# A change to a kernel

A Trainium2 kernel in raw Bass. Each change is traced through the code before it is run; then its result is given, and at the end why.

## The inputs

From the reference program:

~~~python
kernel_name = 'mk_macaron_d1_jaxref_r2_974712'
_drawn_inputs = setup_inputs
def setup_inputs(seed: int=0):
    np.random.seed(seed)
    _w = jnp.asarray
    def _L0_attn_setup():
        import jax, jax.numpy as jnp
        import numpy as np
        B, S, DIM, H = (2, 1024, 512, 16)
        D = DIM // H
        def _xavier(key, shape):
            a = float(np.sqrt(6.0 / (shape[0] + shape[1])))
            return jax.random.uniform(key, shape, minval=-a, maxval=a, dtype=jnp.float32)
        def _split_heads(t):
            b, s, _ = t.shape
            return t.reshape(b, s, H, D).transpose(0, 2, 1, 3).reshape(b * H, s, D)
        key = jax.random.key(seed)
        ks = jax.random.split(key, 8)
        x = jax.random.normal(ks[0], (B, S, DIM), dtype=jnp.float32)
        Wq = _xavier(ks[1], (DIM, DIM))
        Wk = _xavier(ks[2], (DIM, DIM))
        Wv = _xavier(ks[3], (DIM, DIM))
        Wo = _xavier(ks[4], (DIM, DIM))
        bq = jax.random.normal(ks[5], (DIM,), dtype=jnp.float32) * 0.02
        bk = jax.random.normal(ks[6], (DIM,), dtype=jnp.float32) * 0.02
        bv = jax.random.normal(ks[7], (DIM,), dtype=jnp.float32) * 0.02
        bo = jnp.zeros((DIM,), dtype=jnp.float32)
        return {'x': x, 'Wq': Wq, 'bq': bq, 'Wk': Wk, 'bk': bk, 'Wv': Wv, 'bv': bv, 'Wo': Wo, 'bo': bo}
    _L0_attn_in = _L0_attn_setup()
    def _L0_ffn_setup():
        import jax, jax.numpy as jnp
        import numpy as np
        B, S, D, E, H, K = (64, 1024, 512, 32, 2048, 8)
        key = jax.random.key(seed)
        k0, k1, k2, k3 = jax.random.split(key, 4)
        x = jax.random.normal(k0, (B, S, D), jnp.float32)
        gate_w = jax.random.normal(k1, (E, D), jnp.float32) * (1.0 / np.sqrt(D))
        gate_b = jnp.zeros((E,), jnp.float32)
        w1 = jax.random.normal(k2, (E, D + 1, H), jnp.float32) * (1.0 / np.sqrt(D + 1))
        w2 = jax.random.normal(k3, (E, H + 1, D), jnp.float32) * (1.0 / np.sqrt(H + 1))
        return {'x': x, 'gate_w': gate_w, 'gate_b': gate_b, 'w1': w1, 'w2': w2}
    _L0_ffn_in = _L0_ffn_setup()
    _d = {'L0_attn_x': _L0_attn_in['x'], 'L0_attn_Wq': _L0_attn_in['Wq'], 'L0_attn_bq': _L0_attn_in['bq'], 'L0_attn_Wk': _L0_attn_in['Wk'], 'L0_attn_bk': _L0_attn_in['bk'], 'L0_attn_Wv': _L0_attn_in['Wv'], 'L0_attn_bv': _L0_attn_in['bv'], 'L0_attn_Wo': _L0_attn_in['Wo'], 'L0_attn_bo': _L0_attn_in['bo'], 'L0_ffn_gate_w': _L0_ffn_in['gate_w'], 'L0_ffn_gate_b': _L0_ffn_in['gate_b'], 'L0_ffn_w1': _L0_ffn_in['w1'], 'L0_ffn_w2': _L0_ffn_in['w2']}
    _x0 = _d['L0_attn_x']
    _d['L0_attn_x'] = jax.random.normal(jax.random.fold_in(jax.random.key(seed), 1), (8, 1024, 512), dtype=_x0.dtype)
    del _x0
    return _d
def setup_inputs(seed=0):
    import zlib
    import numpy as np
    out = dict(_drawn_inputs(seed))
    spreads = {'L0_attn_bo': (0.0, 0.1), 'L0_ffn_gate_b': (0.0, 2.0)}
    factors = {'L0_attn_bq': 64.0, 'L0_attn_bk': 64.0, 'L0_attn_bv': 2.881}
    for name, (base, spread) in spreads.items():
        noise = np.random.default_rng([zlib.crc32(name.encode()), seed]).standard_normal(out[name].shape)
        drawn = base * np.exp(spread * noise) if base else spread * noise
        out[name] = jnp.asarray(drawn.astype(out[name].dtype))
    for name, factor in factors.items():
        out[name] = (out[name] * factor).astype(out[name].dtype)
    return out
~~~

## The kernel

This version passes the check below. Parts that the changes do not touch are left out, as marked.

~~~python
import concourse.bass as bass
from concourse import mybir
from contextlib import ExitStack
class Engine:
    def __init__(self, eng):
        self.eng, self.met = eng, {}
    def wait_ge(self, sem, value):
        if value > self.met.get(id(sem), 0):
            self.eng.wait_ge(sem, value)
            self.met[id(sem)] = value
    def dma_start(self, out, in_):
        return self.eng.dma_start(out, in_)
def macaron_block(nc, x, Wq, bq, Wk, bk, Wv, bv, Wo, bo, gate_w, gate_b, w1, w2, out):
    F = mybir.dt.float32
# ... lines 15 to 18 left out
    B, S, D, E, H = 8, 1024, 512, 32, 2048
    NT = B * S // 128
    LOWEST = -3.4028234663852886e38
    EPS = 1e-5
# ... lines 23 to 31 left out
    with ctx:
# ... lines 33 to 35 left out
        big2 = ctx.enter_context(nc.sbuf_tensor("big2", [128, SIZE - CUT], F))
        base = nc.sbuf_base - 4 * SIZE
        ps = ctx.enter_context(nc.psum_tensor("ps", [128, 8, 512], F))
        def sem(name):
            return ctx.enter_context(nc.semaphore(name))
# ... lines 41 to 59 left out
        IDN, TRI = a.take(128), a.take(128)
        tri_at = a.at
        a.take(256)
        GT = a.take(128).rearrange("p (k e) -> p k e", k=4)
        BK, BO = a.take(512), a.take(512)
        sm_at = a.at
        SM = a.take(384)
# ... lines 67 to 93 left out
        WOH, WOL = (halves(f"wo{i}", xg_at + 2048 * i, 2048).rearrange("p (k n) -> p k n", k=4) for i in range(2))
        KH, KL, ATH, ATL = (halves(f"s{i}", wo_at + 512 * i, 512) for i in range(4))
        UPTO, AFTER = (halves(f"tri{i}", tri_at + 128 * i, 128) for i in range(2))
# ... lines 97 to 104 left out
        X1 = [s.take(512) for _ in range(4)]
        PB = [s.take(1536).rearrange("p (u n) -> p u n", u=3) for _ in range(2)]
        X2, AT = s.take(512), s.take(512)
        PB += [s.take(1536).rearrange("p (u n) -> p u n", u=3) for _ in range(2)]
        QT, KT = s.take(512), s.take(512)
        ST = s.take(2048).rearrange("p (r n) -> p r n", r=4)
        XT3A = [s.take(512).rearrange("p (k t) -> p k t", k=4) for _ in range(2)]
        L = [at(xs_at, 1024), s.take(1024)]
        assert s.at == 4 * SLOT
        n3 = Area(hid_at)
        NX = 13
        XN3 = [n3.take(512) for _ in range(NX)]
        KV = [n3.take(128) for _ in range(2)]
        XT3 = [n3.take(512).rearrange("p (k t) -> p k t", k=4) for _ in range(2)]
        XT3 += XT3A
        assert n3.at <= oc_at + 2048
        PR = B1
# ... lines 122 to 128 left out
        TILES = [[XLA[n // 4][:, n % 4, :] for n in range(4 * NX4)], XN3]
        XS = [at(wo_at + XW * i, XW) for i in range(11)] + [at(xs_at + XW * i, XW) for i in range(5)]
        PICK, RANK = M[0][:, 0, :], M[0][:, 1, :]
        WT = [BK[:, 32 * i:32 * i + 32] for i in range(16)]
        ST6 = [SM[:, 8 * i:8 * i + 6] for i in range(4)]
        MV = [SM[:, 32 + 4 * i:34 + 4 * i] for i in range(4)]
        VE = [SM[:, 48 + i:49 + i] for i in range(4)]
        RS = [SM[:, 52 + i:53 + i] for i in range(4)]
        NHALF = SM[:, 56:57]
        GB = SM[:, 57:58]
# ... lines 139 to 142 left out
        NM = [SM[:, 76 + i:77 + i] for i in range(2)]
        RSUM = SM[:, 74:75]
        DEN = SM[:, 80:96]
        RDEN = SM[:, 96:112]
        MVG = [SM[:, 112 + 8 * i:120 + 8 * i].rearrange("p (t m) -> p t m", m=2) for i in range(2)]
        VEG, RSG, NMG = ([SM[:, p + 4 * i:p + 4 + 4 * i] for i in range(2)] for p in (128, 136, 144))
        STD = SM[:, 160:224]
        BVT = SM[:, 224:228]
        SX2 = [SM[:, 228 + i:229 + i] for i in range(2)]
        SQ2 = [SM[:, 230 + i:231 + i] for i in range(2)]
# ... lines 153 to 156 left out
        SX1 = [SM[:, 6 + 8 * i:7 + 8 * i] for i in range(2)]
        SQ1 = [SM[:, 22 + 8 * i:23 + 8 * i] for i in range(2)]
        NG = NT // 4
        def sem(name):
            return ctx.enter_context(nc.semaphore(name))
        def sems(name, n):
            return [sem(f"{name}{i}") for i in range(n)]
        d_gw, d_bias, d_b1, d_b2 = (sem(n) for n in ("d_gw", "d_bias", "d_b1", "d_b2"))
        d_xg, d_ring, d_wst = sems("d_xg", NX4), sems("d_ring", 8), sems("d_wst", 2)
        d_xts, d_xgl, d_pst = sems("d_xts", 3), sems("d_xgl", 2), sems("d_pst", 2)
        d_os, d_ms, d_pb = sems("d_os", 2), sems("d_ms", 2), sems("d_pb", 4)
        d_x1, d_x2 = sems("d_x1", 4), sems("d_x2", 2)
        d_mt, d_pick, d_fs = sem("d_mt"), sems("d_pick", 2), sem("d_fs")
        s_rank, s_cnt, s_own, s_twt = (sem(n) for n in ("s_rank", "s_cnt", "s_own", "s_twt"))
        s_cst, s_selc, s_tri, s_gwT, s_gt, s_bk, s_ht0 = (sem(n) for n in (
            "s_cst", "s_selc", "s_tri", "s_gwT", "s_gt", "s_bk", "s_ht0"))
        s_bst4, s_bag4, s_ve4, s_std, s_rs4, s_nm4, s_norm, s_tp4, s_xt4a, s_xt4d, s_lg4, s_L4 = (sem(n) for n in (
            "s_bst4", "s_bag4", "s_ve4", "s_std", "s_rs4", "s_nm4", "s_norm", "s_tp4", "s_xt4a", "s_xt4d", "s_lg4",
            "s_L4"))
        s_top, s_exp, s_rsum, s_wt, s_mtr, s_mt, s_mtok, s_pr3, s_mend, s_mg = (
            sem(n) for n in ("s_top", "s_exp", "s_rsum", "s_wt", "s_mtr", "s_mt", "s_mtok",
                             "s_pr3", "s_mend", "s_mg"))
        s_used, s_hg, s_htT, s_ht, s_pt, s_sel, s_o = (sem(n) for n in (
            "s_used", "s_hg", "s_htT", "s_ht", "s_pt", "s_sel", "s_o"))
        s_wT, s_wth, s_wtl, s_bo, s_bo2, s_xsh, s_xsl, s_pu, s_pea, s_ped = (sem(n) for n in (
# ... lines 182 to 189 stand in the diff
            "s_kh", "s_kl", "s_after", "s_ath", "s_atl", "s_woh", "s_wol"))
        s_upto, s_pr, s_red, s_rcp, s_qn, s_kv, s_kva, s_nm = (sem(n) for n in (
            "s_upto", "s_pr", "s_red", "s_rcp", "s_qn", "s_kv", "s_kva", "s_nm"))
        s_op, s_x2, s_x2sq, s_x2ve, s_x2rs, s_x2n, s_g3T, s_xt3, s_lg3, s_L3, s_fin, s_fout = (
            sem(n) for n in ("s_op", "s_x2", "s_x2sq", "s_x2ve", "s_x2rs", "s_x2n", "s_g3T", "s_xt3", "s_lg3",
                             "s_L3", "s_fin", "s_fout"))
        def slot_of(g):
            return g % 4 if g < 4 * E else (4, 5, 6, 7, 2, 0, 1, 3)[g % 8]
        turn, turns = {}, [0] * 8
        before = {}
        for g in range(8 * E):
            before[g] = max((h for h in range(g) if slot_of(h) == slot_of(g)), default=None)
            turns[slot_of(g)] += 1
            turn[g] = turns[slot_of(g)]
        def xt4_on_dve(n):
            g, j = n // 4, n % 4
            return j == 3 or (j == 1 and g % 2 == 0)
# ... lines 207 to 214 stand in the diff
            return t.rearrange("p (g n) -> p g n", g=4)
        def batch(g, after):
            b = (g - after) // 2
            return [b] if (g - after) % 2 == 0 and 0 <= b < B else []
        def load_done(g):
            return d_xg[g % NX4], 16 * (g // NX4 + 1)
        def mm(o, l, r, start, stop):
            return nc.tensor.matmul(o, l, r, start=start, stop=stop, skip_group_check=True)
        def transpose4(k, src):
            for j in range(4):
                t = nc.tensor.transpose(ps[:, k, 128 * j:128 * j + 128], src[:, 128 * j:128 * j + 128], IDN[:, :])
            return t
        def tt(o, p, q, op):
            return nc.vector.tensor_tensor(o, p, q, op)
        def consts_pool(pool):
            n = 0
            for o, v in ((IDN, 0.0), (TRI, 1.0), (HALF, 0.5), (NHALF, -0.5), (MG[:, :, 256:280], 0.0)):
# ... lines 232 to 240 left out
            select(TRI, [[1, 128]], -1, 0, ALU.is_ge, 0.0)
# ... lines 242 to 250 left out
        def hidden_pool(pool, p):
# ... lines 252 to 255 left out
            else:
                pool.wait_ge(s_mtok, 16)
# ... lines 258 to 260 left out
        def keybias_pool(pool):
            pool.wait_ge(d_bias, 16 * 11)
            pool.wait_ge(s_rs4, NG)
            nc.gpsimd.tensor_tensor(BK, BK, BQ, ALU.add).then_inc(s_bk, 1)
        def consts_act(act):
            act.wait_ge(s_cst, 7)
            nc.scalar.copy(UPTO, TRI).then_inc(s_tri, 1)
            nc.scalar.activation(AFTER, TRI, ACT.Identity, scale=-1.0, bias=1.0).then_inc(s_tri, 1)
        def topk_max(dve, e):
            R_ = quad(e % 8)
            if e < 8:
                dve.wait_ge(s_L4, 2 * e + 2)
            else:
                dve.wait_ge(s_L3, 8 * (e - 8) + 8)
            nc.vector.max(T8[R_, :], L[e // 8][R_, :]).then_inc(s_top, 1)
        def topk_replace(dve, e):
            R_, b, m = quad(e % 8), e % 8, e // 8
            dve.wait_ge(s_top, 4 * e + 1)
            nc.vector.match_replace(M[m][R_, b // 4, :], T8[R_, :], L[e // 8][R_, :], LOWEST).then_inc(s_top, 1)
            nc.vector.tensor_scalar(NMX[R_, :], T8[R_, 0:1], -1.0, None, ALU.mult).then_inc(s_top, 1)
        def topk_mask(dve, e):
            R_, b, m = quad(e % 8), e % 8, e // 8
            W = M[m][R_, b // 4, :]
            dve.wait_ge(s_top, 4 * e + 2)
            tt(W, L[e // 8][R_, :], W, ALU.not_equal).then_inc(s_top, 1)
        def topk_exp(act, e):
            R_ = quad(e % 8)
            act.wait_ge(s_top, 4 * e + 4)
            nc.scalar.activation(L[e // 8][R_, :], L[e // 8][R_, :], ACT.Exp, bias=NMX[R_, :], accum_out=SUM[R_, :]).then_inc(s_exp, 1)
        def topk_weights(dve, e):
            R_, b, m = quad(e % 8), e % 8, e // 8
            W = M[m][R_, b // 4, :]
            dve.wait_ge(s_exp, e + 1)
            nc.vector.reciprocal(RSUM[R_, :], SUM[R_, :]).then_inc(s_rsum, 1)
            dve.wait_ge(s_rsum, e + 1)
            nc.vector.scalar_tensor_tensor(out=W, in0=L[e // 8][R_, :], scalar=RSUM[R_, :], in1=W, op0=ALU.mult,
                                           op1=ALU.mult).then_inc(s_wt, 1)
        def merge_transpose_pe(pe, e, k):
            b, m = e % 8, e // 8
            q = 32 * (b % 4)
            pe.wait_ge(s_wt, e + 1)
            for c in range(8):
                t = nc.tensor.transpose(ps[:, k, 32 * c:32 * c + 32],
                                        M[m][q:q + 32, b // 4, 128 * c:128 * c + 128], IDN[q:q + 32, q:q + 32])
            t.then_inc(s_mtr, 1)
        def merge_transpose_act(act, e, k):
            act.wait_ge(s_mtr, e + 1)
            act.wait_ge(s_mtok, e)
            if e > 8:
                act.wait_ge(d_mt, 16 * (e - 8))
            nc.scalar.copy(MT, ps[:, k, 0:256].rearrange("p (c e) -> p c e", c=8)).then_inc(s_mt, 1)
        def merge_tokens_pe(pe, e, k):
            b, m = e % 8, e // 8
            pe.wait_ge(s_mt, e + 1)
            for h in range(2):
                for c in range(4):
                    t = mm(ps[32 * c:32 * c + 32, k, :], MT[:, 4 * h + c, :],
                           TILES[m][(8 * b + 4 * h + c) % len(TILES[m])], h == 0, h == 1)
            t.then_inc(s_mtok, 1)
        def merge_tokens_act(act, e, k):
            act.wait_ge(s_mtok, e + 1)
            act.wait_ge(s_mend, e)
            nc.scalar.copy(PR3[e // 8], ps[:, k, :]).then_inc(s_pr3, 1)
        def merge_end_pe(pe, e, k):
            pe.wait_ge(s_pr3, e + 1)
            for j in range(4):
                t = nc.tensor.transpose(ps[:, k, 128 * j:128 * j + 128],
                                        PR3[e // 8].rearrange("p (c k) -> p k c", k=4)[:, j, :], IDN[:, :])
            t.then_inc(s_mend, 1)
        def merge_end_dve(dve, e, k):
            dve.wait_ge(s_mend, e + 1)
            if e >= 8:
                dve.wait_ge(s_used, 4 * E - 2)
            nc.vector.tensor_reduce(
                MG[:, :, 0:256].rearrange("p k (e b) -> p k e b", b=8)[:, :, :, e % 8],
                ps[:, k, :].rearrange("p (k q e) -> p k e q", k=4, q=4), AX.X, ALU.add).then_inc(s_mg, 1)
# ... lines 337 to 394 left out
        def gate_act(act):
            act.wait_ge(s_gwT, 1)
            nc.scalar.copy(GT, ps[:, 0, 0:128].rearrange("p (k e) -> p k e", k=4)).then_inc(s_gt, 1)
            for g in range(-2, NG + 5):
                for j in range(4):
# ... lines 400 to 406 left out
                    if 0 <= g + 1 < NG:
                        h = g + 1
                        act.wait_ge(s_nm4, h + 1)
                        nc.scalar.activation(XLA[h % NX4][:, j, :], XLA[h % NX4][:, j, :], ACT.Identity,
                                             bias=NMG[h % 2][:, j:j + 1],
                                             scale=RSG[h % 2][:, j:j + 1]).then_inc(s_norm, 1)
                if 0 <= g - 1 < NG:
# ... lines 414 to 419 left out
                    nc.scalar.activation(L[0][q:q + 32, 512 * i:512 * i + 512], ps[q:q + 32, 4, :], ACT.Identity,
                                         bias=GB[q:q + 32, :]).then_inc(s_L4, 1)
# ... lines 422 to 697 left out
        def ahead_act(act, t):
# ... lines 699 to 703 left out
            for u in range(2):
                q = 3 * t + u
                act.wait_ge(s_pu, q + 1)
                nc.scalar.activation(PST[t % 2][:, u, :], ps[:, 2 + q % 2, :], ACT.Identity,
                                     scale=STD[:, t:t + 1]).then_inc(s_pea, 1)
# ... lines 709 to 740 left out
        def outer_pe(pe, v):
# ... lines 742 to 744 left out
            for k in range(4):
                mm(ps[:, v % 2, :], OCH[h][:, k, :], WTH[u][:, k, :], k == 0, False)
                mm(ps[:, v % 2, :], OCH[h][:, k, :], WTL[u][:, k, :], False, False)
                t = mm(ps[:, v % 2, :], OCL[h][:, k, :], WTH[u][:, k, :], False, k == 3)
            t.then_inc(s_ow, 1)
        def outer_act(act, v):
            act.wait_ge(s_ow, v + 1)
            nc.scalar.copy(OW[v], ps[:, v % 2, :]).then_inc(s_os, 1)
        def outer_sp(sp, h):
# ... lines 754 to 758 left out
            for u in range(3):
                sp.wait_ge(s_os, 3 * h + u + 1)
                for b in range(4 * h, 4 * h + 4):
                    sp.dma_start(OS[b][32 * u:32 * u + 32, :], OW[3 * h + u][quad(b), :]).then_inc(d_os[h], 16)
        def attention_sp(sp):
            def load_x1(n):
                sp.dma_start(X1[n % 4], xs[n]).then_inc(d_x1[n % 4], 16)
            def load_p(n):
                sp.wait_ge(d_pst[n % 2], 16 * (n // 2 + 1))
                sp.dma_start(PB[n % 4], pd[n]).then_inc(d_pb[n % 4], 16)
# ... lines 769 to 785 left out
            for n in range(-2, NT + 2):
                if 4 <= n + 3 < NT:
                    sp.wait_ge(s_x2, n)
                    load_x1(n + 3)
                if 0 <= n - 1 < NT:
                    sp.wait_ge(s_x2, n)
                    sp.dma_start(x2s[n - 1][:, 0:D], X2).then_inc(d_x2[(n - 1) % 2], 16)
                    sp.dma_start(outs[n - 1], X2).then_inc(d_x2[(n - 1) % 2], 16)
                if n >= 13 and (n - 13) % 8 == 0 and n < NT:
                    store_mt(sp, (n - 13) // 8)
                if 0 <= n and n + 4 < NT:
                    sp.wait_ge(s_av, n + 1)
                    load_p(n + 4)
                m = n + 2
                if 0 <= m < NT and m % 8 == 7 and m // 8 + 2 < B:
                    sp.wait_ge(s_c, m + 1)
# ... lines 802 to 806 left out
                if n == NT:
                    sp.wait_ge(s_pr, NT)
                    load_b1(sp)
            sp.wait_ge(s_av, NT)
            sp.wait_ge(s_op, NT)
            load_chunk(sp, 4 * E + 3)
            load_chunk(sp, 4 * E + 4)
            sp.wait_ge(s_x2, NT)
            load_chunk(sp, 4 * E + 5)
            sp.wait_ge(s_x2n, NT)
            sp.wait_ge(d_x2[0], 32 * (NT // 2))
            sp.wait_ge(d_x2[1], 32 * (NT // 2))
            load_chunk(sp, 4 * E + 6)
            sp.wait_ge(s_lg3, NT // 4)
            sp.wait_ge(s_wt, 16)
            load_chunk(sp, 4 * E + 7)
            store_mt(sp, 7)
            sp.wait_ge(s_mg, 16)
# ... lines 825 to 856 stand in the diff
                    for g in range(4):
                        for r in range(4):
                            at_ = 128 * g + 32 * r
# ... lines 860 to 904 stand in the diff
                    pe.wait_ge(d_os[b // 4], 16 * 16)
                    for u in range(4):
# ... lines 907 to 947 stand in the diff
            nc.scalar.copy(WOH, WO).then_inc(s_woh, 1)
            for v in range(6):
# ... lines 950 to 974 stand in the diff
                    act.wait_ge(s_wol, 1)
# ... lines 976 to 1061 stand in the diff
                    else:
                        nc.vector.tensor_copy(KV[1], ps[:, 3, 0:128]).then_inc(s_kva, 1)
                if 0 <= n - 1 < NT:
                    m = n - 1
                    dve.wait_ge(s_op, m + 1)
                    dve.wait_ge(s_x1b, m + 1)
                    if m:
                        dve.wait_ge(s_x2n, m)
# ... lines 1070 to 1133 stand in the diff
                           allow_small_or_imprecise_dtypes=True).then_inc(s_rank, 1)
            pool.wait_ge(s_rank, 1)
            nc.gpsimd.memset(EARLIER, 1.0).then_inc(s_rank, 1)
            pool.wait_ge(s_rank, 2)
            nc.gpsimd.affine_select(out=EARLIER, in_=EARLIER, compare_op=ALU.is_ge, fill=0.0, base=-1,
                                    pattern=[[1, 128]], channel_multiplier=-1).then_inc(s_rank, 1)
            for q in range(3):
                pool.wait_ge(s_rank, 3 + q)
                nc.gpsimd.memset(EARLIER[32 * q:32 * q + 32, 32 * q + 32:128], 0.0).then_inc(s_rank, 1)
            for h in range(2):
                for q in range(4):
                    pool.wait_ge(s_rank, 6 + 4 * h + q)
                    nc.gpsimd.memset(ROW0[h][32 * q:32 * q + 32, :], float(S * (4 * h + q) - 1)).then_inc(s_rank, 1)
        def pick_dve(dve, h):
            dve.wait_ge(s_c, NT)
# ... lines 1149 to 1151 left out
        def rank_pe(pe, h):
            pe.wait_ge(s_rank, 14)
            pe.wait_ge(s_own, 7 * h + 1)
            for i in range(2):
                t = mm(ps[:, 2 + i, :], EARLIER, PICK[:, 512 * i:512 * i + 512], True, True)
            t.then_inc(s_cnt, 1)
        def rank_dve(dve, h):
            n = 7 * h
            dve.wait_ge(s_cnt, h + 1)
            for i in range(2):
                P_ = PICK[:, 512 * i:512 * i + 512]
                nc.vector.scalar_tensor_tensor(out=P_, in0=ps[:, 2 + i, :], scalar=0.0, in1=P_, op0=ALU.is_equal,
                                               op1=ALU.mult).then_inc(s_own, 1)
            dve.wait_ge(s_own, n + 3)
            tt(PICK, PICK, RANK, ALU.mult).then_inc(s_own, 1)
# ... lines 1167 to 1169 left out
            nc.vector.tensor_scalar(NONE, T8, 0.0, float(4 * B * S), ALU.is_equal, ALU.mult).then_inc(s_own, 1)
            dve.wait_ge(s_own, n + 6)
            nc.vector.scalar_tensor_tensor(out=IDX[:, 8 * h:8 * h + 8], in0=T8, scalar=ROW0[h], in1=NONE, op0=ALU.add,
                                           op1=ALU.add).then_inc(s_own, 1)
        def gather_pool(pool):
            pool.wait_ge(d_mt, 16 * B)
            for i in range(2):
                pool.wait_ge(d_x2[i], 32 * (NT // 2))
            pool.wait_ge(s_op, NT)
            for i in range(16):
                pool.wait_ge(s_own, 7 * (i // 8) + 7)
                nc.gpsimd.indirect_dma_start(
                    out=XS[i], out_offset=None, in_=xmd,
                    in_offset=bass.IndirectOffsetOnAxis(ap=IDX[:, i:i + 1], axis=0),
                    bounds_check=B * S - 1, oob_is_err=False).then_inc(d_pick[i // 8], 16)
        def weight_dve(dve, i):
            dve.wait_ge(d_pick[i // 8], 16 * 8)
            nc.vector.transpose(WT[i], XS[i][:, D:XW]).then_inc(s_twt, 1)
        def final_pe(pe):
            pe.wait_ge(s_twt, 16)
            for i in range(16):
# ... lines 1191 to 1193 left out
                for q in range(4):
                    R_ = slice(32 * q, 32 * q + 32)
                    t = mm(ps[R_, i % 4, :], WT[i][R_, :], O[R_, h, :], True, True)
                t.then_inc(s_fin, 1)
        def final_dve(dve):
            for i in range(16):
                dve.wait_ge(s_fin, i + 1)
                nc.vector.scalar_tensor_tensor(out=XS[i][:, 0:D], in0=ps[:, i % 4, :], scalar=0.5,
                                               in1=XS[i][:, 0:D], op0=ALU.mult, op1=ALU.add).then_inc(s_fout, 1)
        def final_pool(pool):
            for i in range(16):
                pool.wait_ge(s_fout, i + 1)
                nc.gpsimd.indirect_dma_start(
                    out=outr, out_offset=bass.IndirectOffsetOnAxis(ap=IDX[:, i:i + 1], axis=0),
                    in_=XS[i][:, 0:D], in_offset=None,
                    bounds_check=B * S - 1, oob_is_err=False).then_inc(d_fs, 16)
# ... lines 1210 to 1272 left out
~~~

## The check

Each version is built for the chip and then run in the instruction-level simulator with its race detector on. The run must end, and the outputs must be finite and agree with the reference within bounds. A version can fail by a data race, a semaphore race, a deadlock, NaN or inf, wrong values, a read of memory that it has not written, or a refusal by the build. The simulator fills memory that was never written with NaN and refuses most reads of bytes that still belong to an earlier tile.

## Change 1, to the kernel above

~~~diff
--- before.py
+++ after.py
@@ -182,8 +182,8 @@
             "s_wT", "s_wth", "s_wtl", "s_bo", "s_bo2", "s_xsh", "s_xsl", "s_pu", "s_pea", "s_ped"))
         s_oc, s_ocT, s_och, s_ocl, s_ow, s_os = (sem(n) for n in (
             "s_oc", "s_ocT", "s_och", "s_ocl", "s_ow", "s_os"))
-        s_c, s_x1, s_tk, s_tq, s_tv, s_x1sq, s_x1ve, s_x1rs, s_x1b = (sem(n) for n in (
-            "s_c", "s_x1", "s_tk", "s_tq", "s_tv", "s_x1sq", "s_x1ve", "s_x1rs", "s_x1b"))
+        s_c, s_x1, s_tk, s_tqv, s_x1sq, s_x1ve, s_x1rs, s_x1b = (sem(n) for n in (
+            "s_c", "s_x1", "s_tk", "s_tqv", "s_x1sq", "s_x1ve", "s_x1rs", "s_x1b"))
         s_eb, s_qb, s_qe, s_ke, s_v, s_ktT, s_kt, s_qtT, s_qt, s_S, s_st, s_av, s_at = (sem(n) for n in (
             "s_eb", "s_qb", "s_qe", "s_ke", "s_v", "s_ktT", "s_kt", "s_qtT", "s_qt", "s_S", "s_st", "s_av", "s_at"))
         s_kh, s_kl, s_after, s_ath, s_atl, s_woh, s_wol = (sem(n) for n in (
@@ -207,8 +207,10 @@
         on_dve = [sum(xt4_on_dve(m) for m in range(n)) for n in range(NT + 1)]
         def kvs(n):
             return 7 * (n // 8) + min(n % 8, 7)
-        def logged(m):
-            return m // 4 * 4
+        def groups(k):
+            return max(0, min((k - 1) // 4, NT // 4))
+        def steps(k, first):
+            return 8 + max(0, min((k - first) // 8 + 1, B))
         def quad(b):
             return slice(32 * (b % 4), 32 * (b % 4) + 32)
         def h4(t):
@@ -825,32 +827,42 @@
             load_b2(sp)
             sp.wait_ge(d_mt, 16 * B)
         def attention_pe(pe):
+            def bank1(k):
+                pe.wait_ge(s_L3, 4 * groups(k))
+                pe.wait_ge(s_mt, steps(k, 12))
+                pe.wait_ge(s_pr3, steps(k, 14))
+                pe.wait_ge(s_mg, steps(k, 15))
             center_pe(pe)
             for v in range(5):
                 outer_pe(pe, v)
             pe.wait_ge(s_tri, 2)
             pe.wait_ge(s_wol, 1)
-            for n in range(-2, NT + 9):
+            for n in range(-2, NT + 8):
                 live = 0 <= n < NT
-                nxt = 0 <= n + 1 < NT
                 c, i = n % 8, n % 4
-                gb, done = divmod(n - 10, 8)
-                if live and c < 7:
-                    pe.wait_ge(s_pr, n + 1)
-                    mm(ps[:, 2, :], AFTER, KH, False, False)
-                    mm(ps[:, 2, :], AFTER, KL, False, False).then_inc(s_after, 1)
                 if live:
-                    pe.wait_ge(s_ke, n + 1)
-                    pe.wait_ge(s_x2, n - 1)
-                    pe.wait_ge(s_L3, logged(n - 2))
-                    if n > 8:
-                        pe.wait_ge(s_mt, 8 + (n - 5) // 8)
-                        pe.wait_ge(s_pr3, 8 + (n - 7) // 8)
-                        pe.wait_ge(s_mg, 8 + (n - 8) // 8)
-                    transpose4(0, PB[i][:, 1, :]).then_inc(s_ktT, 1)
-                    pe.wait_ge(s_qn, n + 1)
+                    pe.wait_ge(s_kt, n + 1)
+                    pe.wait_ge(s_qt, n + 1)
+                    pe.wait_ge(s_st, n)
+                    for s_ in (s_x1sq, s_tk, s_tqv):
+                        pe.wait_ge(s_, min(n + 2, NT))
+                    for g in range(4):
+                        for r in range(4):
+                            R_ = slice(32 * r, 32 * r + 32)
+                            t = mm(ps[:, 4 + r, 128 * g:128 * g + 128], h4(KT)[R_, g, :], h4(QT)[R_, g, :], True, True)
+                            if g == 3:
+                                t.then_inc(s_S, 1)
+                if 0 <= n - 2 < NT:
+                    pe.wait_ge(s_x2n, n - 1)
+                    pe.wait_ge(s_qt, min(n + 1, NT))
                     pe.wait_ge(s_xt3, n - 2)
-                    transpose4(1, PB[i][:, 0, :]).then_inc(s_qtT, 1)
+                    bank1(n - 1)
+                    transpose4(1, XN3[(n - 2) % NX]).then_inc(s_g3T, 1)
+                if 0 <= n - 1 < NT:
+                    pe.wait_ge(s_atl, n)
+                    for g in range(4):
+                        t = mm(ps[:, 0, :], h4(ATL)[:, g, :], WOH[:, g, :], False, g == 3)
+                    t.then_inc(s_op, 1)
                 if live and c < 7:
                     pe.wait_ge(s_v, n + 1)
                     pe.wait_ge(s_at, n)
@@ -860,45 +872,50 @@
                             t = mm(ps[32 * r:32 * r + 32, 3, 32 * g:32 * g + 32], PB[i][:, 1, at_:at_ + 32],
                                    PB[i][:, 2, at_:at_ + 32], True, True)
                     t.then_inc(s_kv, 1)
-                if live:
-                    pe.wait_ge(s_kt, n + 1)
-                    pe.wait_ge(s_qt, n + 1)
-                    for s_ in (s_x1sq, s_tk, s_tq, s_tv):
-                        pe.wait_ge(s_, min(n + 2, NT))
-                    for g in range(4):
-                        for r in range(4):
-                            R_ = slice(32 * r, 32 * r + 32)
-                            t = mm(ps[:, 4 + r, 128 * g:128 * g + 128], h4(KT)[R_, g, :], h4(QT)[R_, g, :], True, True)
-                            if g == 3:
-                                t.then_inc(s_S, 1)
-                if 0 <= n - 1 < NT:
-                    pe.wait_ge(s_ath, n)
-                    pe.wait_ge(s_x2, n - 1)
-                    if n == NT:
-                        pe.wait_ge(s_mg, 15)
-                    for g in range(4):
-                        mm(ps[:, 0, :], h4(ATH)[:, g, :], WOH[:, g, :], g == 0, False)
-                        mm(ps[:, 0, :], h4(ATH)[:, g, :], WOL[:, g, :], False, False)
-                    pe.wait_ge(s_atl, n)
-                    for g in range(4):
-                        t = mm(ps[:, 0, :], h4(ATL)[:, g, :], WOH[:, g, :], False, g == 3)
-                    t.then_inc(s_op, 1)
-                if nxt:
+                if 0 <= n + 1 < NT:
                     pe.wait_ge(s_pr, n + 1)
                     pe.wait_ge(s_kh, n + 2)
                     mm(ps[:, 2, :], UPTO, KH, (n + 1) % 8 == 0, False)
+                if n > 0 and n % 4 == 1 and n - 2 < NT:
+                    pe.wait_ge(s_xt3, n - 1)
+                    for k in range(4):
+                        for j in range(4):
+                            t = mm(ps[32 * j:32 * j + 32, 1, 0:128], GT[:, k, :], XT3[j][:, k, :], k == 0, k == 3)
+                    t.then_inc(s_lg3, 1)
+                if n >= 12 and c in (4, 6, 7):
+                    pe.wait_ge(s_xt3, min(n - 1, NT))
+                    bank1(n - 1)
+                if n >= 12 and c == 4:
+                    merge_transpose_pe(pe, 8 + (n - 12) // 8, 1)
+                if n >= 14 and c == 6:
+                    merge_tokens_pe(pe, 8 + (n - 14) // 8, 1)
+                if n >= 15 and c == 7:
+                    merge_end_pe(pe, 8 + (n - 15) // 8, 1)
+                if 0 <= n + 1 < NT:
                     pe.wait_ge(s_kl, n + 2)
                     mm(ps[:, 2, :], UPTO, KL, False, False).then_inc(s_upto, 1)
-                if 0 <= n - 2 < NT:
-                    pe.wait_ge(s_x2n, n - 1)
-                    pe.wait_ge(s_qt, min(n + 1, NT))
-                    pe.wait_ge(s_xt3, n - 2)
-                    transpose4(1, XN3[(n - 2) % NX]).then_inc(s_g3T, 1)
+                if live:
+                    pe.wait_ge(s_at, n)
+                    pe.wait_ge(s_kva, kvs(n + 1))
+                    if c:
+                        for g in range(4):
+                            for r in range(4):
+                                R_ = slice(32 * r, 32 * r + 32)
+                                mm(ps[R_, 3, 128 * g:128 * g + 128], KV[c % 2][R_, 32 * g:32 * g + 32],
+                                   h4(QT)[R_, g, :], g == 0, False)
+                    pe.wait_ge(s_v, n + 1)
+                    pe.wait_ge(s_st, n + 1)
+                    for g in range(4):
+                        for r in range(4):
+                            o = ps[32 * r:32 * r + 32, 3, 128 * g:128 * g + 128]
+                            t = mm(o, PB[i][:, 2, 128 * g + 32 * r:128 * g + 32 * r + 32],
+                                   h4(ST[:, r, :])[:, g, :], c == 0, True)
+                    t.then_inc(s_av, 1)
                 m = n + 2
                 if m < NT:
                     if live:
-                        pe.wait_ge(s_st, 4 * n + 4)
-                    for s_ in (s_x1sq, s_tk, s_tq, s_tv):
+                        pe.wait_ge(s_st, n + 1)
+                    for s_ in (s_x1sq, s_tk, s_tqv):
                         pe.wait_ge(s_, n + 2)
                     b = m // 8
                     pe.wait_ge(d_ms[b % 2], 64 * (b // 2 + 1))
@@ -907,41 +924,30 @@
                         t = mm(ps[:, 4 + u, :], MS[b % 2][32 * u:32 * u + 32, 128 * (m % 8):128 * (m % 8) + 128],
                                OS[b][32 * u:32 * u + 32, :], True, True)
                     t.then_inc(s_c, 1)
-                if 0 <= n - 2 < NT and (n - 2) % 4 == 3:
-                    pe.wait_ge(s_x2, min(n, NT))
-                    pe.wait_ge(s_xt3, n - 1)
-                    for k in range(4):
-                        for j in range(4):
-                            t = mm(ps[32 * j:32 * j + 32, 0, 0:128], GT[:, k, :], XT3[j][:, k, :], k == 0, k == 3)
-                    t.then_inc(s_lg3, 1)
-                if n >= 10 and done in (2, 4, 5):
-                    pe.wait_ge(s_x2, min(n, NT))
-                    pe.wait_ge(s_L3, logged(min(n, NT + 2) - 2))
-                if n >= 10 and done == 2:
-                    merge_transpose_pe(pe, 8 + gb, 0)
-                if n >= 10 and done == 4:
-                    merge_tokens_pe(pe, 8 + gb, 0)
-                if n >= 10 and done == 5:
-                    merge_end_pe(pe, 8 + gb, 0)
-                if live:
-                    pe.wait_ge(s_v, n + 1)
-                    pe.wait_ge(s_at, n)
-                    pe.wait_ge(s_kva, kvs(n + 1))
-                    pe.wait_ge(s_st, 4 * n + 4)
-                    if c:
-                        for g in range(4):
-                            for r in range(4):
-                                R_ = slice(32 * r, 32 * r + 32)
-                                mm(ps[R_, 3, 128 * g:128 * g + 128], KV[c % 2][R_, 32 * g:32 * g + 32],
-                                   h4(QT)[R_, g, :], g == 0, False)
-                    for g in range(4):
-                        for r in range(4):
-                            o = ps[32 * r:32 * r + 32, 3, 128 * g:128 * g + 128]
-                            t = mm(o, PB[i][:, 2, 128 * g + 32 * r:128 * g + 32 * r + 32],
-                                   h4(ST[:, r, :])[:, g, :], c == 0, True)
-                    t.then_inc(s_av, 1)
                 if n == -2:
                     outer_pe(pe, 5)
+                m = n + 1
+                if 0 <= m < NT:
+                    if m == 0:
+                        pe.wait_ge(s_os, 6)
+                    pe.wait_ge(s_ke, m + 1)
+                    pe.wait_ge(s_x2sq, m - 1)
+                    transpose4(0, PB[m % 4][:, 1, :]).then_inc(s_ktT, 1)
+                    if m % 8 < 7:
+                        pe.wait_ge(s_pr, m + 1)
+                        mm(ps[:, 2, :], AFTER, KH, False, False)
+                        mm(ps[:, 2, :], AFTER, KL, False, False).then_inc(s_after, 1)
+                    pe.wait_ge(s_qn, m + 1)
+                    pe.wait_ge(s_xt3, n - 1)
+                    bank1(n)
+                    transpose4(1, PB[m % 4][:, 0, :]).then_inc(s_qtT, 1)
+                if live:
+                    pe.wait_ge(s_kt, min(n + 2, NT))
+                    pe.wait_ge(s_x2sq, n)
+                    pe.wait_ge(s_ath, n + 1)
+                    for g in range(4):
+                        mm(ps[:, 0, :], h4(ATH)[:, g, :], WOH[:, g, :], g == 0, False)
+                        mm(ps[:, 0, :], h4(ATH)[:, g, :], WOL[:, g, :], False, False)
         def attention_act(act):
             center_act(act)
             act.wait_ge(s_xsl, NT)
@@ -950,25 +956,32 @@
                 outer_act(act, v)
             act.wait_ge(s_bk, 1)
             nc.scalar.activation(BK, BK, ACT.Exp).then_inc(s_eb, 1)
-            for n in range(-2, NT + 9):
+            for n in range(-2, NT + 8):
                 live = 0 <= n < NT
                 nxt = 0 <= n + 1 < NT
-                m = n + 1
-                gb, done = divmod(n - 10, 8)
+                m, c = n + 1, n % 8
                 if nxt:
                     act.wait_ge(s_x1, m + 1)
+                    act.wait_ge(s_x1ve, m - 1)
                     nc.scalar.activation(ps[:, 7, :], X1[m % 4], ACT.Square, bias=SX1[m % 2], scale=-float(D),
                                          accum_out=SQ1[m % 2]).then_inc(s_x1sq, 1)
                 if live:
-                    act.wait_ge(s_ktT, n + 1)
-                    act.wait_ge(s_S, 4 * n)
-                    nc.scalar.copy(KT, ps[:, 0, :]).then_inc(s_kt, 1)
                     act.wait_ge(s_qtT, n + 1)
                     act.wait_ge(s_av, n)
                     nc.scalar.copy(QT, ps[:, 1, :]).then_inc(s_qt, 1)
+                if 0 <= n - 2 < NT:
+                    t = n - 2
+                    act.wait_ge(s_nm, t + 1)
+                    if t >= NX:
+                        act.wait_ge(s_mtok, 8 + (t - NX) // 8 + 1)
+                    nc.scalar.activation(XN3[t % NX], X2, ACT.Identity, bias=NM[t % 2],
+                                         scale=RS[2 + t % 2]).then_inc(s_x2n, 1)
                 if nxt:
+                    act.wait_ge(s_tqv, m + 1)
+                    act.wait_ge(s_x1rs, m + 1)
+                    nc.scalar.activation(PB[m % 4][:, 0, :], PB[m % 4][:, 0, :], ACT.Exp,
+                                         scale=RS[m % 2]).then_inc(s_qe, 1)
                     act.wait_ge(s_tk, m + 1)
-                    act.wait_ge(s_x1rs, m + 1)
                     nc.scalar.activation(PB[m % 4][:, 1, :], PB[m % 4][:, 1, :], ACT.Exp,
                                          scale=RS[m % 2]).then_inc(s_ke, 1)
                     act.wait_ge(s_ke, m + 1)
@@ -976,86 +989,60 @@
                     act.wait_ge(s_upto, m)
                     act.wait_ge(s_after, kvs(m))
                     nc.scalar.copy(KH, PB[m % 4][:, 1, :]).then_inc(s_kh, 1)
-                    act.wait_ge(s_tq, m + 1)
-                    nc.scalar.activation(PB[m % 4][:, 0, :], PB[m % 4][:, 0, :], ACT.Exp,
-                                         scale=RS[m % 2]).then_inc(s_qe, 1)
-                    act.wait_ge(s_tv, m + 1)
-                    nc.scalar.activation(PB[m % 4][:, 2, :], PB[m % 4][:, 2, :], ACT.Identity,
-                                         scale=RS[m % 2]).then_inc(s_v, 1)
-                if 0 <= n - 2 < NT:
-                    t = n - 2
-                    act.wait_ge(s_nm, t + 1)
-                    if t >= NX:
-                        act.wait_ge(s_mtok, 8 + (t - NX) // 8 + 1)
-                    nc.scalar.activation(XN3[t % NX], X2, ACT.Identity, bias=NM[t % 2],
-                                         scale=RS[2 + t % 2]).then_inc(s_x2n, 1)
+                if n >= 11 and c == 3:
+                    topk_exp(act, 8 + (n - 11) // 8)
                 if 0 <= n - 2 < NT:
                     act.wait_ge(s_g3T, n - 1)
                     act.wait_ge(s_lg3, (n - 2) // 4)
                     nc.scalar.copy(XT3[(n - 2) % 4], ps[:, 1, :].rearrange("p (k t) -> p k t", k=4)).then_inc(s_xt3, 1)
+                if nxt:
+                    nc.scalar.activation(PB[m % 4][:, 2, :], PB[m % 4][:, 2, :], ACT.Identity,
+                                         scale=RS[m % 2]).then_inc(s_v, 1)
+                if n >= 12 and c == 4:
+                    merge_transpose_act(act, 8 + (n - 12) // 8, 1)
                 if 0 <= n - 1 < NT:
                     t = n - 1
                     act.wait_ge(s_x2, t + 1)
-                    act.wait_ge(s_atl, t)
-                    nc.scalar.activation(AT, X2, ACT.Square, bias=SX2[t % 2], scale=-float(D),
+                    act.wait_ge(s_x2ve, t - 1)
+                    nc.scalar.activation(ps[:, 0, :], X2, ACT.Square, bias=SX2[t % 2], scale=-float(D),
                                          accum_out=SQ2[t % 2]).then_inc(s_x2sq, 1)
-                if n >= 10 and done == 1:
-                    topk_exp(act, 8 + gb)
-                if 0 <= n - 2 < NT and (n - 2) % 4 == 3:
-                    m = n - 2
-                    q = 32 * (m // 8 % 4)
-                    act.wait_ge(s_lg3, m // 4 + 1)
-                    act.wait_ge(s_wt, 8 + m // 8 - 3)
+                if n >= 14 and c == 6:
+                    merge_tokens_act(act, 8 + (n - 14) // 8, 1)
+                if n > 0 and n % 4 == 1 and n - 2 < NT:
+                    t = n - 2
+                    q = 32 * (t // 8 % 4)
+                    act.wait_ge(s_lg3, t // 4 + 1)
+                    act.wait_ge(s_wt, 8 + t // 8 - 3)
                     for j in range(4):
-                        at_ = 128 * ((m - 3 + j) % 8)
-                        nc.scalar.activation(L[1][q:q + 32, at_:at_ + 128], ps[32 * j:32 * j + 32, 0, 0:128],
+                        at_ = 128 * ((t - 3 + j) % 8)
+                        nc.scalar.activation(L[1][q:q + 32, at_:at_ + 128], ps[32 * j:32 * j + 32, 1, 0:128],
                                              ACT.Identity, bias=GB[32 * j:32 * j + 32, :]).then_inc(s_L3, 1)
-                if n >= 10 and done == 2:
-                    merge_transpose_act(act, 8 + gb, 0)
-                if n >= 10 and done == 4:
-                    merge_tokens_act(act, 8 + gb, 0)
                 if live:
                     act.wait_ge(s_av, n + 1)
                     act.wait_ge(s_atl, n)
-                    act.wait_ge(s_x2sq, n)
                     nc.scalar.copy(AT, ps[:, 3, :]).then_inc(s_at, 1)
                     act.wait_ge(s_at, n + 1)
                     act.wait_ge(s_op, n)
                     nc.scalar.copy(ATH, AT).then_inc(s_ath, 1)
+                if nxt:
+                    act.wait_ge(s_ktT, m + 1)
+                    act.wait_ge(s_S, 4 * m)
+                    nc.scalar.copy(KT, ps[:, 0, :]).then_inc(s_kt, 1)
         def attention_dve(dve):
             center_dve(dve)
             dve.wait_ge(s_woh, 1)
             tt(WOL, WO, WOH.bitcast(F), ALU.subtract).then_inc(s_wol, 1)
-            for n in range(-2, NT + 9):
+            SCORES = ps[:, 4:8, :].rearrange("p r (g t) -> p (r g) t", g=4)
+            MASKED = ST.rearrange("p r (g t) -> p (r g) t", g=4)
+            for n in range(-2, NT + 8):
                 live = 0 <= n < NT
-                nxt = 0 <= n + 1 < NT
                 c = n % 8
-                gb, done = divmod(n - 10, 8)
-                m = n + 1
-                if nxt:
-                    dve.wait_ge(s_c, m + 1)
-                    dve.wait_ge(d_x1[m % 4], 16 * (m // 4 + 1))
-                    nc.vector.scalar_tensor_tensor(out=X1[m % 4], in0=ps[:, 7, :], scalar=0.5, in1=X1[m % 4],
-                                                   op0=ALU.mult, op1=ALU.add,
-                                                   accum_out=SX1[m % 2]).then_inc(s_x1, 1)
-                    dve.wait_ge(d_pb[m % 4], 16 * (m // 4 + 1))
-                    for u, s_ in ((1, s_tk), (0, s_tq), (2, s_tv)):
-                        tt(PB[m % 4][:, u, :], ps[:, 4 + u, :], PB[m % 4][:, u, :], ALU.add).then_inc(s_, 1)
-                if n >= 10 and done == 0:
-                    topk_max(dve, 8 + gb)
-                if n >= 10 and done == 1:
-                    topk_mask(dve, 8 + gb)
-                if n >= 10 and done == 2:
-                    topk_weights(dve, 8 + gb)
                 if live:
+                    dve.wait_ge(s_S, 4 * n + 4)
                     dve.wait_ge(s_av, n)
-                    for r in range(4):
-                        dve.wait_ge(s_S, 4 * n + r + 1)
-                        tt(h4(ST[:, r, :]), h4(ps[:, 4 + r, :]), TRI.unsqueeze(1).broadcast_to([128, 4, 128]),
-                           ALU.mult).then_inc(s_st, 1)
+                    tt(MASKED, SCORES, TRI.unsqueeze(1).broadcast_to([128, 16, 128]), ALU.mult).then_inc(s_st, 1)
                 if live and c < 7:
                     dve.wait_ge(s_kv, kvs(n) + 1)
-                    dve.wait_ge(s_av, n)
                     if c:
                         dve.wait_ge(s_kva, kvs(n))
                         tt(KV[(c + 1) % 2], ps[:, 3, 0:128], KV[c % 2], ALU.add).then_inc(s_kva, 1)
@@ -1070,64 +1057,88 @@
                         dve.wait_ge(d_x2[(m - 1) % 2], 32 * ((m - 1) // 2 + 1))
                     nc.vector.scalar_tensor_tensor(out=X2, in0=ps[:, 0, :], scalar=1.0, in1=X1[m % 4], op0=ALU.mult,
                                                    op1=ALU.add, accum_out=SX2[m % 2]).then_inc(s_x2, 1)
-                if nxt:
-                    j = (n + 1) % 4
-                    dve.wait_ge(s_upto, n + 2)
-                    dve.wait_ge(s_qb, n + 2)
-                    tt(PR, ps[:, 2, :], PB[j][:, 0, :], ALU.mult).then_inc(s_pr, 1)
-                    dve.wait_ge(s_pr, n + 2)
+                m = n + 1
+                if 0 <= m < NT:
+                    dve.wait_ge(s_upto, m + 1)
+                    dve.wait_ge(s_qb, m + 1)
+                    tt(PR, ps[:, 2, :], PB[m % 4][:, 0, :], ALU.mult).then_inc(s_pr, 1)
+                    dve.wait_ge(s_pr, m + 1)
                     nc.vector.tensor_reduce(DEN, PR.rearrange("p (h d) -> p h d", h=16), AX.X, ALU.add).then_inc(s_red, 1)
-                    dve.wait_ge(s_red, n + 2)
-                    dve.wait_ge(s_qn, n + 1)
+                    dve.wait_ge(s_red, m + 1)
+                    dve.wait_ge(s_qn, m)
                     nc.vector.reciprocal(RDEN, DEN).then_inc(s_rcp, 1)
-                if n >= 10 and done == 0:
-                    topk_replace(dve, 8 + gb)
-                if n >= 10 and done == 5:
-                    merge_end_dve(dve, 8 + gb, 0)
+                if n >= 10 and c == 2:
+                    topk_replace(dve, 8 + (n - 10) // 8)
+                if n >= 15 and c == 7:
+                    merge_end_dve(dve, 8 + (n - 15) // 8, 1)
+                if n >= 11 and c == 3:
+                    topk_weights(dve, 8 + (n - 11) // 8)
+                m = n + 2
+                if m < NT:
+                    dve.wait_ge(s_c, m + 1)
+                    dve.wait_ge(d_x1[m % 4], 16 * (m // 4 + 1))
+                    dve.wait_ge(s_x1sq, m - 1)
+                    nc.vector.scalar_tensor_tensor(out=X1[m % 4], in0=ps[:, 7, :], scalar=0.5, in1=X1[m % 4],
+                                                   op0=ALU.mult, op1=ALU.add,
+                                                   accum_out=SX1[m % 2]).then_inc(s_x1, 1)
+                    dve.wait_ge(d_pb[m % 4], 16 * (m // 4 + 1))
+                    tt(PB[m % 4][:, 0::2, :], ps[:, 4:7:2, :], PB[m % 4][:, 0::2, :], ALU.add).then_inc(s_tqv, 1)
+                    tt(PB[m % 4][:, 1, :], ps[:, 5, :], PB[m % 4][:, 1, :], ALU.add).then_inc(s_tk, 1)
+                if n >= 10 and c == 2:
+                    topk_mask(dve, 8 + (n - 10) // 8)
+                if n >= 9 and c == 1:
+                    topk_max(dve, 8 + (n - 9) // 8)
         def attention_pool(pool):
             pool.wait_ge(s_bo2, 1)
             pool.wait_ge(s_eb, 1)
-            for n in range(-2, NT + 2):
-                m = n + 1
+            for n in range(-2, NT + 1):
+                m = n - 1
                 if 0 <= m < NT:
+                    pool.wait_ge(s_x2sq, m + 1)
+                    pool.wait_ge(s_x1b, min(n + 2, NT))
+                    nc.gpsimd.tensor_scalar(VE[2 + m % 2], SQ2[m % 2], 1.0 / D ** 3, EPS, ALU.mult,
+                                            ALU.add).then_inc(s_x2ve, 1)
+                    pool.wait_ge(s_x2ve, m + 1)
+                    pool.wait_ge(s_x2n, m - 1)
+                    nc.gpsimd.tensor_tensor(RS[2 + m % 2], VE[2 + m % 2], NHALF, ALU.pow).then_inc(s_x2rs, 1)
+                q = n + 1
+                if 0 <= q < NT:
+                    Q3 = PB[q % 4][:, 0, :].rearrange("p (h d) -> p h d", h=16)
+                    pool.wait_ge(s_rcp, q + 1)
+                    pool.wait_ge(s_x1b, min(n + 2, NT))
+                    pool.wait_ge(s_x2rs, n)
+                    nc.gpsimd.tensor_tensor(Q3, Q3, RDEN.unsqueeze(2).broadcast_to([128, 16, 32]),
+                                            ALU.mult).then_inc(s_qn, 1)
+                if 0 <= m < NT:
+                    pool.wait_ge(s_qn, min(n + 2, NT))
+                    pool.wait_ge(s_x2rs, m + 1)
+                    nc.gpsimd.tensor_scalar(NM[m % 2], SX2[m % 2], RS[2 + m % 2], -1.0 / D, ALU.mult,
+                                            ALU.mult).then_inc(s_nm, 1)
+                if 0 <= n < NT:
+                    pool.wait_ge(s_ath, n + 1)
+                    pool.wait_ge(s_nm, n)
+                    pool.wait_ge(s_qn, min(n + 2, NT))
+                    nc.gpsimd.tensor_tensor(ATL, AT, ATH.bitcast(F), ALU.subtract).then_inc(s_atl, 1)
+                m = n + 2
+                if m < NT:
                     j = m % 4
-                    Q3 = PB[j][:, 0, :].rearrange("p (h d) -> p h d", h=16)
                     pool.wait_ge(s_x1sq, m + 1)
-                    pool.wait_ge(s_atl, n)
+                    pool.wait_ge(s_atl, n + 1)
+                    pool.wait_ge(s_qn, n + 2)
                     nc.gpsimd.tensor_scalar(VE[m % 2], SQ1[m % 2], 1.0 / D ** 3, EPS, ALU.mult,
                                             ALU.add).then_inc(s_x1ve, 1)
                     pool.wait_ge(s_x1ve, m + 1)
                     for s_ in (s_ke, s_qe, s_v):
                         pool.wait_ge(s_, m - 1)
                     nc.gpsimd.tensor_tensor(RS[m % 2], VE[m % 2], NHALF, ALU.pow).then_inc(s_x1rs, 1)
+                    pool.wait_ge(s_qe, m + 1)
+                    pool.wait_ge(s_x1rs, m + 1)
+                    nc.gpsimd.tensor_tensor(PB[j][:, 0, :], PB[j][:, 0, :], BK, ALU.mult).then_inc(s_qb, 1)
                     pool.wait_ge(s_kh, m + 1)
-                    pool.wait_ge(s_x1rs, m + 1)
+                    pool.wait_ge(s_qb, m + 1)
                     nc.gpsimd.tensor_tensor(KL, PB[j][:, 1, :], KH.bitcast(F), ALU.subtract).then_inc(s_kl, 1)
-                    pool.wait_ge(s_qe, m + 1)
                     pool.wait_ge(s_kl, m + 1)
-                    nc.gpsimd.tensor_tensor(PB[j][:, 0, :], PB[j][:, 0, :], BK, ALU.mult).then_inc(s_qb, 1)
-                    pool.wait_ge(s_qb, m + 1)
                     nc.gpsimd.tensor_tensor(X1[j], X1[j], BO, ALU.add).then_inc(s_x1b, 1)
-                    pool.wait_ge(s_rcp, m + 1)
-                    pool.wait_ge(s_x1b, m + 1)
-                    nc.gpsimd.tensor_tensor(Q3, Q3, RDEN.unsqueeze(2).broadcast_to([128, 16, 32]),
-                                            ALU.mult).then_inc(s_qn, 1)
-                m = n - 1
-                if 0 <= m < NT:
-                    pool.wait_ge(s_x2sq, m + 1)
-                    pool.wait_ge(s_x2n, m - 1)
-                    pool.wait_ge(s_qn, min(n + 2, NT))
-                    nc.gpsimd.tensor_scalar(VE[2 + m % 2], SQ2[m % 2], 1.0 / D ** 3, EPS, ALU.mult,
-                                            ALU.add).then_inc(s_x2ve, 1)
-                    pool.wait_ge(s_x2ve, m + 1)
-                    nc.gpsimd.tensor_tensor(RS[2 + m % 2], VE[2 + m % 2], NHALF, ALU.pow).then_inc(s_x2rs, 1)
-                    pool.wait_ge(s_x2rs, m + 1)
-                    nc.gpsimd.tensor_scalar(NM[m % 2], SX2[m % 2], RS[2 + m % 2], -1.0 / D, ALU.mult,
-                                            ALU.mult).then_inc(s_nm, 1)
-                if 0 <= n < NT:
-                    pool.wait_ge(s_ath, n + 1)
-                    pool.wait_ge(s_nm, n)
-                    nc.gpsimd.tensor_tensor(ATL, AT, ATH.bitcast(F), ALU.subtract).then_inc(s_atl, 1)
         def rank_pool(pool):
             pool.wait_ge(s_c, NT)
             nc.gpsimd.iota(RANK, [[1, S]], base=1, channel_multiplier=0,
~~~

### Trace

1. The hunks in diff order.
   - Semaphores: `s_tq` and `s_tv` merge into `s_tqv`.
   - Helpers: `logged` goes; `groups(k)` and `steps(k, first)` come.
   - PE: the loop is reordered and ends at `NT + 8`. Bank 0 now holds the K transpose, the output projection and a Square target. Bank 1 holds the Q transpose, the X2 transpose, the gate logits and the merges, guarded by `bank1(k)` on `s_L3`, `s_mt`, `s_pr3`, `s_mg`.
   - ACT: reordered; the K copy moves last, Square writes `ps[:, 0, :]`, and logits are read from bank 1.
   - DVE: one masked multiply over banks 4 to 7 (`s_st` now steps by 1), and a fused q/v add over banks 4 and 6.
   - Pool: reordered, with X1 work at m = n + 2.

2. Are the new operands legal? `ps[:, 4:8, :]` regrouped to `[128, 16, 128]` has a uniform step of 128, matching `ST` and the broadcast `TRI`. `ps[:, 4:7:2, :]` picks banks 4 and 6, and `PB[..][:, 0::2, :]` picks u = 0 and 2. Each instruction has one PSUM input. Square writes fp32 to PSUM, which ScalarE may do. These are legal.

3. Does the new order start without deadlock? At n = -2, PE does `s_c` to 1, DVE makes `s_x1`, `s_tqv`, `s_tk` = 1. ACT at n = -1 waits `s_x1` 1 and makes `s_x1sq` 1. Pool at n = -2 (m = 0) waits `s_x1sq` 1 and makes `s_x1rs` 1. ACT then does qe, ke and kh. Pool makes `s_qb`, `s_kl`, and PE at n = -1 reaches `s_upto` 1. DVE multiplies and reduces, pool normalises q, and PE transposes k and q for m = 0. ACT copies `KT` at n = -1 and `QT` at n = 0. No cycle appears.

4. A middle trip, n = 20. PE scores wait `s_kt` 21 (ACT, trip 19) and `s_x1sq` 22 (ACT trip 20, first item, needing `s_x1` 22 from DVE trip 19). `s_atl` 20 comes from pool trip 19. The bank 0 matmuls at the end wait `s_ath` 21, from ACT before its `KT` copy; `s_kt` 22 follows `s_ktT` 22, issued earlier by PE. These all move forward.

5. Is bank 0 safe? The K transpose for m waits `s_x2sq` m - 1, so projection m - 2 has been read by DVE and its Square written. `ATH` matmuls of n wait `s_kt` n + 2 and `s_x2sq` n. Between them and the `ATL` matmuls in the next trip, PE writes only banks 4 to 7 and 1. The first transpose waits `s_os` 6, so the outer products have left. `start` at g == 0 clears the bits. Bank 0 is sound.

6. Does bank 1 hold with the gate logits? The PE condition is `n > 0 and n % 4 == 1 and n - 2 < NT`. A group of four X2 tiles is complete when XT3(3) exists, at n = 5. But n = 1 also satisfies it: 1 > 0, 1 % 4 == 1, -1 < 64. The removed guard `0 <= n - 2 < NT and (n - 2) % 4 == 3` excluded that trip. The block therefore runs at n = 1, 5, ..., 65, which is 17 times and not 16.

7. PE at n = 1: `pe.wait_ge(s_xt3, n - 1)` asks for 0, and the wrapper emits nothing. The matmuls read `XT3[0..3]`, which no copy has yet filled under that name (the first is ACT at n = 2). Whether those bytes hold finite remains of hidden state and weight slots depends on lines left out. They then write `ps[32*j.., 1, 0:128]`.

8. ACT at n = 1 uses the same condition with t = -1. `act.wait_ge(s_lg3, t // 4 + 1)` gives -1 // 4 + 1 = 0, so no wait is emitted. `act.wait_ge(s_wt, 8 + t // 8 - 3)` gives 4, long met. ACT then reads bank 1 with four activations into `L[1][96:128, 512:1024]`. Does another wait on ACT order this after PE's logits of n = 1? In ACT trip 1 the waits before it include `s_x2` 1 (from `s_op` 1, PE trip 1 before the logits), `s_tqv` 2, `s_x1rs` 2, `s_tk` 2 and `s_upto` 1. The logits come after UPTO·KH and before UPTO·KL in PE trip 1, and `s_upto` 2 is not awaited by ACT before this read. Nothing orders the bank 1 write with the ACT read. It is a race on one bank and the same partitions; the Trainium skill's PSUM page makes simultaneous TensorE write and ScalarE read of one bank and quadrant a collision.

9. Is the reverse direction closed? PE's `transpose4(1, PB[m % 4][:, 0, :])` at the end of trip 1 waits `bank1(1)`: `groups(1)` = 0, so no `s_L3` wait. Its `s_qn` 3 comes from pool trip 1, which follows `s_x2sq` 1, placed before the logit reads on ACT. So ACT's reads are unordered with this write as well.

10. Does the extra group shift later counts? After n = 1, `s_L3` = 4. At n = 5 `bank1(5)` asks for 4 and is already satisfied, while ACT's real reads raise it from 4 to 8. The Q transpose for m = 6 may overwrite bank 1 during them. `topk_max` for e = 8 at n = 9 waits `s_L3` 8, now reached at n = 5, so DVE may read `L[1][0:32]` while ACT still writes columns 512 to 1023.

11. The remaining places. Top-k runs at n = 9, 10, 11 and merges at 12, 14, 15; the last is n = 71, the loop's last trip. `load_p(n + 4)` behind `s_av` n + 1 and `load_x1(n + 3)` behind `s_x2` n still follow the last readers. `X1` and `PB` adds at m = n + 2 wait their DMA counts. No stall arises, since the extra increments only release waits early.

12. Weighing. The n = 1 trip is certain from the printed condition. Its matmul may touch unwritten bytes if the left-out slots were not fully filled, though that area was reused from earlier phases. The bank 1 conflict at n = 1 rests entirely on printed lines, and repeats at n = 5 and n = 9. The forecast is a data race on PSUM bank 1.

Verdict before the run: it fails with a data race (chance of passing: 4 in 100).

### Result

The version read memory that it had not written, or went out of bounds.

~~~text
RuntimeError: Attempt to read data for sbuf tensor big2 (id: 7) accessed memory that's potentially conflicting with
  - och1_60 (line 87, 
~~~

## Trying a fix

Steps 6 and 7 found it. At n = 1 the PE logits read `XT3` before any copy; `XT3[0]` lies in `big2`, likely over `och1_60` (the message's line 87; its list is cut). PE and ACT both need the lower bound back.

~~~diff
--- before.py
+++ after.py
@@ -877,5 +877,5 @@
                     pe.wait_ge(s_kh, n + 2)
                     mm(ps[:, 2, :], UPTO, KH, (n + 1) % 8 == 0, False)
-                if n > 0 and n % 4 == 1 and n - 2 < NT:
+                if n > 2 and n % 4 == 1 and n - 2 < NT:
                     pe.wait_ge(s_xt3, n - 1)
                     for k in range(4):
@@ -1009,5 +1009,5 @@
                 if n >= 14 and c == 6:
                     merge_tokens_act(act, 8 + (n - 14) // 8, 1)
-                if n > 0 and n % 4 == 1 and n - 2 < NT:
+                if n > 2 and n % 4 == 1 and n - 2 < NT:
                     t = n - 2
                     q = 32 * (t // 8 % 4)
~~~

Both blocks now run at n = 5, 9, ..., 65: 16 groups, so `s_lg3` ends at 16 and `s_L3` at 64, as `groups(k)`, `topk_max` and the `XT3` waits count them. The first logits wait `s_xt3` 4, after all four copies. No new wait appears, so a deadlock from the patch is unlikely. The early stop may have hidden a second fault in the reordered loop or in lines left out, but the printed waits close the bank reuse. Chance of passing: 80 in 100.

The patched version passed the check.

The run confirms that excluding n = 1 on both engines clears the fault and that nothing else the check sees was hidden behind it; it does not show which bytes `XT3` shares, and no chip ran it. It is a cure: the trip is gone, and no wait is added. Neither hunk was tested alone. "`XT3[0]` lies in `big2`" guesses at left-out lines.

## Why change 1 failed

The deciding rule is in the check: most reads of bytes that still belong to an earlier tile are refused, whatever their values. The old `0 <= n - 2 < NT` kept the logits off until n = 5.

A chip could be harmed too (not run): `s_lg3` also runs one ahead, so at n = 5 ACT's wait for 1 is already met and it may read bank 1 while PE writes it.

The trace in hindsight. Steps 6 and 7 had the read without a producer. Step 12 went wrong: it discounted that read with "that area was reused from earlier phases". A read of reused bytes that still belong to an earlier tile is what the check refuses in most cases, and `assert n3.at <= oc_at + 2048` hints at an overlap with the old OC space. No schedule supplies the data, so it should have ranked first.

Step 8 miscounts the waits of ACT trip 1: m is 2, so they are `s_tqv` 3, `s_x1rs` 3, `s_tk` 3 and `s_upto` 2. PE raises `s_upto` to 2 in trip 0 and to 3 in trip 1, so the missing order still stands. Step 10 omits that `s_lg3` is also one ahead. The patched version has none of the races named in steps 8 to 10, because the extra trip is gone.

To carry over. When a group guard in a pipelined loop is rewritten from a tile index to the loop counter, evaluate it on the first and last trips. A trip whose wait value is 0 may read buffers with no producer, and the check fails most such reads, whether the bytes were never written or still belong to an earlier tile.
